# A change to a kernel

A Trainium2 kernel in Tile for eight cores. Each change is traced through the code before it is run; then its result is given, and at the end why.

## The inputs

From the reference program:

~~~python
kernel_name = 'mk_flamingo_gated_d1_seqx_r8_c1f298'
~~~

The reference program's inputs, by name, type and shape, before any split over the cores:

~~~text
x: bfloat16 [32, 64, 256]
ctx_2048: bfloat16 [32, 64, 256]
g_xattn: bfloat16 [1]
g_ffn: bfloat16 [1]
L0_xattn_Wq: bfloat16 [256, 256]
L0_xattn_bq: bfloat16 [256]
L0_xattn_Wkv: bfloat16 [256, 512]
L0_xattn_bkv: bfloat16 [512]
L0_xattn_Wp: bfloat16 [256, 256]
L0_xattn_bp: bfloat16 [256]
L0_ffn_router_weight: bfloat16 [8, 256]
L0_ffn_gate_up_proj: bfloat16 [8, 352, 256]
L0_ffn_down_proj: bfloat16 [8, 256, 176]
L0_ffn_sh_gate_w: bfloat16 [704, 256]
L0_ffn_sh_up_w: bfloat16 [704, 256]
L0_ffn_sh_down_w: bfloat16 [256, 704]
L0_ffn_shared_gate_w: bfloat16 [1, 256]
~~~

## The kernel

This version passes the check below.

~~~python
import numpy as np
import concourse.bass as bass
from concourse import mybir
from concourse.kernels.custom_comms.mesh import tile_mesh_allgather_device, tile_mesh_alltoall_device
AF = mybir.ActivationFunctionType
ALU = mybir.AluOpType
AX = mybir.AxisListType
ENG = mybir.EngineType
F32 = mybir.dt.float32
F16 = mybir.dt.float16
BF = mybir.dt.bfloat16
GROUPS = [list(range(8))]
CORE = ("core_a", "core_b", "hbm")
MAGIC = 12582912.0
NT = 16
LEAD = 7
def input_shard_spec():
    return {
        "L0_xattn_Wq": (None, CORE),
        "L0_xattn_bq": (CORE,),
    }
def kernel(tc, ins, outs):
    nc = tc.nc
    x = ins["x"][:, :, :].rearrange("b s d -> (b s) d")
    ctx = ins["ctx_2048"][:, :, :].rearrange("b s d -> (b s) d")
    out = outs[0][:, :, :].rearrange("b s d -> (b s) d")
    Wq, bq = ins["L0_xattn_Wq"], ins["L0_xattn_bq"]
    Wkv, bkv = ins["L0_xattn_Wkv"], ins["L0_xattn_bkv"]
    Wp, bp = ins["L0_xattn_Wp"], ins["L0_xattn_bp"]
    rw, gup, dwn = ins["L0_ffn_router_weight"], ins["L0_ffn_gate_up_proj"], ins["L0_ffn_down_proj"]
    sg, su, sd = ins["L0_ffn_sh_gate_w"], ins["L0_ffn_sh_up_w"], ins["L0_ffn_sh_down_w"]
    sgw = ins["L0_ffn_shared_gate_w"]
    pid = nc.partition_id()
    cst_np = np.zeros((128, 257), np.float32)
    cst_np[:, 0:128] = np.eye(128)
    for h in range(2):
        for d in range(16):
            cst_np[h * 16 + d, 128 + h * 32 + d] = 1.0
    cst_np[64:, 256] = 255.0
    cst_d = nc.inline_tensor(cst_np, name="cst_c")
    ind_np = np.zeros((9, 2176), np.float16)
    for f in range(2112):
        ind_np[min(f // 176, 8), f] = 1.0
    ind_d = nc.inline_tensor(ind_np, name="ind_c")
    dd = nc.dram_tensor("down_cols", [256, 2176], BF)
    with (
        tc.sbuf_pool(name="const", bufs=1) as cp,
        tc.sbuf_pool(name="work", bufs=2) as wp,
        tc.sbuf_pool(name="epool", bufs=11) as ep,
        tc.psum_pool(name="ps1", bufs=2) as ps1,
        tc.psum_pool(name="ps2", bufs=3) as ps2,
        tc.psum_pool(name="ps3", bufs=1) as ps3,
    ):
        ctxT = cp.tile([128, 2, 2048], BF, name="ctxT")
        xT = cp.tile([128, 2, 2048], BF, name="xT")
        sqT = cp.tile([128, 2, 2048], BF, name="sqT")
        wkv = cp.tile([128, 2, 64], BF, name="wkv")
        bkv_s = cp.tile([128, 64], BF, name="bkv_s")
        wq = cp.tile([128, 2, 32], BF, name="wq")
        cst = cp.tile([128, 257], F32, name="cst")
        bqb = cp.tile([128, 32], BF, name="bqb")
        gts = cp.tile([128, 2], BF, name="gts")
        bpb = cp.tile([128, 256], BF, name="bpb")
        wps = cp.tile([128, 2, 256], BF, name="wps")
        rws = cp.tile([9, 256], BF, name="rws")
        xown = cp.tile([128, 2, 256], BF, name="xown")
        wgT = cp.tile([128, 2, 2112], BF, name="wgT")
        wuT = cp.tile([128, 2, 2112], BF, name="wuT")
        dT = cp.tile([128, 17, 256], BF, name="dT")
        ind = cp.tile([9, 17, 128], F16, name="ind")
        ident = cst[:, 0:128]
        nc.vector.memset(bkv_s[:], 0.0)
        def tr(eng, dst, src, r0, r1):
            eng.dma_start_transpose(out=dst[:, :, r0:r1], in_=src[r0:r1, :])
        tbl = cp.tile([1, 1], F32, name="tbl")
        nc.vector.memset(tbl[:], 0.0)
        xh = cp.tile([128, 2, 256], BF, name="xh")
        tr(nc.sync, ctxT, ctx, 0, 512)
        with nc.allow_non_contiguous_dma(reason="column slices of the kv weights"):
            for p in range(2):
                nc.scalar.dma_start(
                    out=wkv[:, :, p * 32 : p * 32 + 32],
                    in_=Wkv[:, bass.ds(pid * 32 + p * 256, 32)].rearrange("(k p) n -> p k n", p=128),
                )
            nc.scalar.dma_start(
                out=bkv_s[0:1, :],
                in_=bkv[:].rearrange("(p n) -> p n", p=2)[:, bass.ds(pid * 32, 32)].unsqueeze(0),
            )
        nc.scalar.activation(tbl[:], tbl[:], AF.Sqrt)
        nc.gpsimd.dma_start(out=wq[:], in_=Wq[:, :].rearrange("(k p) n -> p k n", p=128))
        nc.gpsimd.dma_start(out=xh[:], in_=x[0:256, :].rearrange("(t p) d -> p t d", p=128))
        nc.gpsimd.dma_start(out=cst[:], in_=cst_d[:, :])
        nc.gpsimd.dma_start(out=bqb[:], in_=bq[:].partition_broadcast(128))
        tr(nc.sync, xT, x, 0, 256)
        tr(nc.sync, ctxT, ctx, 512, 1024)
        tr(nc.sync, ctxT, ctx, 1024, 1536)
        tr(nc.sync, ctxT, ctx, 1536, 2048)
        tr(nc.sync, xT, x, 256, 1024)
        tr(nc.sync, xT, x, 1024, 2048)
        nc.sync.dma_start(out=gts[:, 0:1], in_=ins["g_xattn"][:].partition_broadcast(128))
        nc.sync.dma_start(out=gts[:, 1:2], in_=ins["g_ffn"][:].partition_broadcast(128))
        nc.sync.dma_start(out=rws[0:8, :], in_=rw[:, :])
        nc.sync.dma_start(out=rws[8:9, :], in_=sgw[:, :])
        nc.sync.dma_start(out=ind[:], in_=ind_d[:, :].rearrange("e (c r) -> e c r", r=128))
        nc.sync.dma_start(out=bpb[:], in_=bp[:].partition_broadcast(128))
        nc.sync.dma_start(out=wps[:], in_=Wp[:, :].rearrange("(k p) n -> p k n", p=128))
        for g in range(2):
            nc.sync.dma_start(out=xown[:, g, :], in_=x[bass.ds(pid * 128 + g * 1024, 128), :])
        nc.sync.dma_start(
            out=dd[:, 0:1408].rearrange("h (e i) -> h e i", e=8), in_=dwn[:, :, :].rearrange("e h i -> h e i")
        )
        nc.sync.dma_start(out=dd[:, 1408:2112], in_=sd[:, :])
        nc.sync.dma_start(out=dd[:, 2112:2176], in_=sd[:, 0:64])
        for e in range(8):
            nc.sync.dma_start_transpose(out=wgT[:, :, e * 176 : (e + 1) * 176], in_=gup[e, 0:176, :])
            nc.sync.dma_start_transpose(out=wuT[:, :, e * 176 : (e + 1) * 176], in_=gup[e, 176:352, :])
        nc.sync.dma_start_transpose(out=wgT[:, :, 1408:2112], in_=sg[:, :])
        nc.sync.dma_start_transpose(out=wuT[:, :, 1408:2112], in_=su[:, :])
        nc.sync.dma_start_transpose(out=dT[:], in_=dd[:, :])
        zer = cp.tile([128, 512], BF, name="zer")
        nc.vector.memset(zer[:], 0.0)
        sel0 = cp.tile([128, 128], BF, name="sel0")
        nc.vector.memset(sel0[:], 0.0)
        nc.vector.memset(sel0[0:1, :], 1.0)
        ones32 = cp.tile([32, 128], F32, name="ones32")
        nc.vector.memset(ones32[:], 1.0)
        o256 = cp.tile([128, 128], BF, name="o256")
        nc.vector.memset(o256[:], 1.0 / 256.0)
        k1024 = cp.tile([128, 1], F16, name="k1024")
        nc.vector.memset(k1024[:], 1024.0)
        one16 = cp.tile([128, 1], BF, name="one16")
        nc.vector.memset(one16[:], 1.0 / 256.0)
        mhalf = cp.tile([128, NT], F32, name="mhalf")
        nc.vector.memset(mhalf[:], -0.5)
        Kn = cp.tile([128, NT, 2, 64], BF, name="Kn")
        Qn = cp.tile([128, NT, 2, 64], BF, name="Qn")
        nc.gpsimd.memset(Kn[:, :, :, 50:64], 0.0)
        nc.gpsimd.memset(Kn[:, :, :, 48:50], 1.0)
        nc.gpsimd.memset(Qn[:, :, :, 48:64], 0.0)
        Vst = cp.tile([128, NT, 128], F16, name="Vst")
        nc.gpsimd.memset(Vst[:, :, 64:128], 1.0)
        for h in range(2):
            nc.gpsimd.memset(Vst[:, :, h * 32 + 16 : h * 32 + 32], 0.0)
        identb = cp.tile([128, 128], BF, name="identb")
        bq4 = cp.tile([128, 32], F32, name="bq4")
        wc = cp.tile([128, 2, 32], F32, name="wc")
        wch = cp.tile([128, 2, 2, 33], BF, name="wch")
        cms = cp.tile([128, 32], F32, name="cms")
        nc.vector.memset(wch[:, 0, :, 32:33], 1.0 / 256.0)
        nc.vector.memset(wch[:, 1, :, 32:33], 0.0)
        KT = cp.tile([128, 2048], BF, name="KT")
        ks = cp.tile([128, NT, 64], F32, name="ks")
        rs = cp.tile([128, NT], F32, name="rs")
        qs = cp.tile([128, NT, 34], F32, name="qs")
        QT1 = cp.tile([128, 2048], BF, name="QT1")
        QT2 = cp.tile([128, 2048], BF, name="QT2")
        svc = cp.tile([128, 2], F32, name="svc")
        vof = cp.tile([128, 1], F32, name="vof")
        tg = cp.tile([128, 2], F32, name="tg")
        rwT = cp.tile([128, 2, 9], F32, name="rwT")
        osend = [cp.tile([128, 8, 18], F32, name=f"osend{g}") for g in range(2)]
        orecv = [cp.tile([128, 8, 18], F32, name=f"orecv{g}") for g in range(2)]
        def quant(src, dst, n, order, name, te):
            sh = [128, n, 2, 16]
            lo_at, hi2_at = (16, 32) if order == "k" else (32, 16)
            am, sc, ri = (cp.tile([128, n, 2], F32, name=f"{v}{name}") for v in ("am", "sc", "ri"))
            qi, qh = (cp.tile(sh, F32, name=f"{v}{name}") for v in ("qi", "qh"))
            nc.vector.tensor_reduce(am[:], src, AX.X, ALU.max, apply_absolute_value=True)
            yield
            nc.vector.tensor_scalar(sc[:], am[:], 1.0 / 127.0, 1e-8, ALU.mult, ALU.max)
            yield
            nc.vector.reciprocal(ri[:], sc[:])
            yield
            te.tensor_tensor(qi[:], src, ri[:].unsqueeze(3).to_broadcast(sh), ALU.mult)
            yield
            nc.vector.tensor_scalar(qi[:], qi[:], MAGIC, MAGIC + 127.0, ALU.add, ALU.min)
            yield
            nc.vector.tensor_scalar(qi[:], qi[:], MAGIC - 127.0, MAGIC, ALU.max, ALU.subtract)
            yield
            hi = dst[:, :, :, 0:16]
            scb = sc[:].unsqueeze(3).to_broadcast(sh)
            if te is nc.vector:
                nc.vector.tensor_tensor(hi, qi[:], scb, ALU.mult)
            te.tensor_tensor(qh[:], qi[:], scb, ALU.mult)
            yield
            if te is not nc.vector:
                nc.scalar.copy(hi, qh[:])
                yield
            te.tensor_tensor(dst[:, :, :, lo_at : lo_at + 16], qh[:], hi, ALU.subtract)
            nc.scalar.copy(dst[:, :, :, hi2_at : hi2_at + 16], hi)
            yield
        def run(*gens, steps=None):
            gens = list(gens)
            n = 0
            while gens and (steps is None or n < steps):
                for g in list(gens):
                    try:
                        next(g)
                    except StopIteration:
                        gens.remove(g)
                n += 1
        V = {}
        def k_proj(q):
            pool, tag = (ps1, "s1") if q < 2 else (ps2, "s2")
            kv = pool.tile([128, 4, 64], F32, tag=tag, name="kvp")
            for j in range(4):
                t = q * 4 + j
                for k in range(2):
                    nc.tensor.matmul(
                        kv[:, j, :], ctxT[:, k, t * 128 : (t + 1) * 128], wkv[:, k, :], start=(k == 0), stop=False
                    )
                nc.tensor.matmul(kv[:, j, :], sel0[:], bkv_s[:], start=False, stop=True)
            nc.scalar.copy(ks[:, q * 4 : q * 4 + 4, :], kv[:])
        def k_quant(q):
            src = ks[:, q * 4 : q * 4 + 4, 0:32].rearrange("p t (h d) -> p t h d", h=2)
            return quant(src, Kn[:, q * 4 : q * 4 + 4, :, :], 4, "k", f"k{q}", nc.vector)
        def k_trans(q):
            tp = ps2.tile([128, 512], BF, tag="s2", name="ktp")
            for j in range(4):
                nc.tensor.transpose(
                    tp[:, j * 128 : (j + 1) * 128], Kn[:, q * 4 + j, :, :].rearrange("p h c -> p (h c)"), identb[:]
                )
            nc.scalar.copy(KT[:, q * 512 : (q + 1) * 512], tp[:])
        def squares(t0, n):
            c = slice(t0 * 128, (t0 + n) * 128)
            if t0 == 2:
                nc.gpsimd.tensor_tensor(sqT[:, :, c], xT[:, :, c], xT[:, :, c], ALU.mult)
            else:
                nc.scalar.activation(sqT[:, :, c], xT[:, :, c], AF.Square)
        def q_proj(t0, n):
            qp = ps2.tile([128, n, 34], F32, tag="s2", name="qp")
            for j in range(n):
                c = slice((t0 + j) * 128, (t0 + j + 1) * 128)
                for k in range(2):
                    for s in range(2):
                        nc.tensor.matmul(
                            qp[:, j, 0:33],
                            xT[:, k, c],
                            wch[:, s, k, :],
                            start=(k == 0 and s == 0),
                            stop=(k == 1 and s == 1),
                        )
            for j in range(n):
                c = slice((t0 + j) * 128, (t0 + j + 1) * 128)
                for k in range(2):
                    nc.tensor.matmul(qp[:, j, 33:34], sqT[:, k, c], one16[:], start=(k == 0), stop=(k == 1))
            nc.scalar.copy(qs[:, t0 : t0 + n, :], qp[:])
        def q_norm(t0, n):
            te = nc.gpsimd
            sl = slice(t0, t0 + n)
            m2 = cp.tile([128, n], F32, name=f"m2{t0}")
            v = cp.tile([128, n], F32, name=f"v{t0}")
            mean = qs[:, sl, 32]
            te.tensor_tensor(m2[:], mean, mean, ALU.mult)
            te.tensor_tensor(v[:], qs[:, sl, 33], m2[:], ALU.subtract)
            te.tensor_scalar(v[:], v[:], 0.0, 1e-5, ALU.max, ALU.add)
            nc.scalar.activation(m2[:], v[:], AF.Sqrt)
            yield
            nc.vector.reciprocal(rs[:, sl], m2[:])
            q = cp.tile([128, n, 32], F32, name=f"qn{t0}")
            te.tensor_tensor(q[:], qs[:, sl, 0:32], rs[:, sl].unsqueeze(2).to_broadcast([128, n, 32]), ALU.mult)
            te.tensor_tensor(q[:], q[:], bq4[:].unsqueeze(1).to_broadcast([128, n, 32]), ALU.add)
            yield
            src = q[:].rearrange("p t (h d) -> p t h d", h=2)
            yield from quant(src, Qn[:, sl, :, :], n, "q", f"q{t0}", te)
        def q_stats():
            st = cp.tile([128, 2, 6], F32, name="qst")
            mv = cp.tile([128, 2, 2], F32, name="qmv")
            nc.vector.bn_stats(st[:, 0, :], xh[:, 0, :])
            yield
            nc.vector.bn_stats(st[:, 1, :], xh[:, 1, :])
            yield
            for j in range(2):
                nc.vector.bn_aggr(mv[:, j, :], st[:, j, :])
            yield
            ve = cp.tile([128, 2], F32, name="qve")
            nc.vector.tensor_scalar(ve[:], mv[:, :, 1], 1e-5, None, ALU.add)
            nc.gpsimd.tensor_tensor(rs[:, 0:2], ve[:], mhalf[:, 0:2], ALU.pow)
            yield
        def q_weights(cm):
            nc.vector.tensor_copy(cms[:], cm[:])
            yield
            nc.vector.tensor_tensor(wc[:], wq[:], cms[:].unsqueeze(1).to_broadcast([128, 2, 32]), ALU.subtract)
            yield
            nc.vector.tensor_scalar(wc[:], wc[:], 0.25, None, ALU.mult)
            yield
            nc.vector.tensor_copy(wch[:, 0, :, 0:32], wc[:])
            yield
            nc.vector.tensor_tensor(wch[:, 1, :, 0:32], wc[:], wch[:, 0, :, 0:32], ALU.subtract)
            yield
        def q_first():
            qp = ps2.tile([128, 2, 32], F32, tag="s2", name="qp0")
            for j in range(2):
                c = slice(j * 128, (j + 1) * 128)
                for k in range(2):
                    for w in range(2):
                        nc.tensor.matmul(
                            qp[:, j, :],
                            xT[:, k, c],
                            wch[:, w, k, 0:32],
                            start=(k == 0 and w == 0),
                            stop=(k == 1 and w == 1),
                        )
            q = cp.tile([128, 2, 32], F32, name="qn0")
            V["q0"] = (qp, q)
        def q_first_quant():
            qp, q = V["q0"]
            for j in range(2):
                nc.vector.scalar_tensor_tensor(q[:, j, :], qp[:, j, :], rs[:, j : j + 1], bq4[:], ALU.mult, ALU.add)
            yield
            src = q[:].rearrange("p t (h d) -> p t h d", h=2)
            yield from quant(src, Qn[:, 0:2, :, :], 2, "q", "q0", nc.vector)
        def q_trans(t0, n):
            tp = ps2.tile([128, n * 128], BF, tag="s2", name="qtp")
            for j in range(n):
                nc.tensor.transpose(
                    tp[:, j * 128 : (j + 1) * 128], Qn[:, t0 + j, :, :].rearrange("p h c -> p (h c)"), identb[:]
                )
            nc.scalar.copy(QT1[:, t0 * 128 : (t0 + n) * 128], tp[:])
        def v_scale(part):
            if part == 0:
                V["vam"] = vam = cp.tile([128, 32], F32, name="vam")
                nc.vector.tensor_reduce(
                    vam[:], ks[:, :, 32:64].rearrange("p t c -> p c t"), AX.X, ALU.max, apply_absolute_value=True
                )
                return
            vam = V["vam"]
            vp = ps3.tile([128, 512], F32, tag="acc", name="vp")
            nc.tensor.transpose(vp[0:32, 0:128], vam[:], ident)
            V["vp"] = vp
        def v_bcast(part):
            if part == 1:
                vp2 = ps3.tile([128, 512], F32, tag="acc", name="vp2")
                nc.tensor.matmul(vp2[:, 0:32], ones32[:], V["dg"][:], start=True, stop=True)
                nc.tensor.matmul(vp2[:, 32:33], cst[0:32, 128:256], V["sv"][:], start=True, stop=True)
                V["rvb"] = rvb = cp.tile([128, 33], F32, name="rvb")
                nc.scalar.copy(rvb[:], vp2[:, 0:33])
                return
            V["sv"] = sv = cp.tile([32, 1], F32, name="sv")
            nc.vector.tensor_reduce(sv[:], V["vp"][0:32, 0:128], AX.X, ALU.max)
            nc.vector.tensor_scalar(sv[:], sv[:], 1.0 / 127.0, 1e-8, ALU.mult, ALU.max)
            rv = cp.tile([32, 1], F32, name="rv")
            nc.vector.reciprocal(rv[:], sv[:])
            dg = cp.tile([32, 32], F32, name="dg")
            nc.vector.tensor_scalar(dg[:], cst[0:32, 0:32], rv[:], None, ALU.mult)
            V["dg"] = dg
        def v_scaled():
            rvb = V["rvb"]
            vq = cp.tile([128, NT, 32], F32, name="vq")
            nc.gpsimd.tensor_tensor(
                vq[:], ks[:, :, 32:64], rvb[:, 0:32].unsqueeze(1).to_broadcast([128, NT, 32]), ALU.mult
            )
            nc.gpsimd.tensor_tensor(svc[:, 0:1], rvb[:, 32:33], cst[:, 256:257], ALU.add)
            nc.gpsimd.tensor_scalar(svc[:, 1:2], rvb[:, 32:33], -1.0, 0.0, ALU.mult, ALU.add)
            V["vq"] = vq
        def v_round():
            vq = V["vq"]
            nc.vector.tensor_scalar(vq[:], vq[:], MAGIC, MAGIC + 127.0, ALU.add, ALU.min)
            for h in range(2):
                nc.vector.tensor_scalar(
                    Vst[:, :, h * 32 : h * 32 + 16],
                    vq[:, :, h * 16 : h * 16 + 16],
                    MAGIC - 127.0,
                    MAGIC,
                    ALU.max,
                    ALU.subtract,
                )
        def v_sum():
            vsp = ps3.tile([128, 512], F32, tag="acc", name="vsp")
            for t in range(NT):
                nc.tensor.matmul(vsp[:, 0:1], Vst[:, t, :], k1024[:], start=(t == 0), stop=(t == NT - 1))
            nc.scalar.activation(vof[:], vsp[:, 0:1], AF.Identity, scale=svc[:, 1:2])
        mp, nm, Et, Rt, acc, accs = {}, {}, {}, {}, {}, {}
        S1 = {}
        def scores(i):
            t, kc = i // 4, i % 4
            S1[i] = s = ps1.tile([128, 2, 512], F32, tag="s1", name="s1")
            for h in range(2):
                nc.tensor.matmul(
                    s[:, h, :],
                    QT1[64 * h : 64 * h + 64, t * 128 : (t + 1) * 128],
                    KT[64 * h : 64 * h + 64, kc * 512 : (kc + 1) * 512],
                    start=True,
                    stop=True,
                )
        def row_max(i):
            t, kc = i // 4, i % 4
            if kc == 0:
                mp[t] = wp.tile([128, 4, 2], F32, name="mp")
            nc.vector.tensor_reduce(mp[t][:, kc, :], S1[i][:], AX.X, ALU.max)
            if kc == 3:
                nm[t] = wp.tile([128, 2], F32, name="nm")
                nc.vector.tensor_reduce(nm[t][:], mp[t][:].rearrange("p k h -> p h k"), AX.X, ALU.max, negate=True)
        def neg_max(t):
            nc.gpsimd.tensor_copy(Qn[:, t, :, 48:49], nm[t][:].unsqueeze(2))
            nc.gpsimd.tensor_tensor(Qn[:, t, :, 49:50], nm[t][:].unsqueeze(2), Qn[:, t, :, 48:49], ALU.subtract)
        def q2_trans(t):
            tp = ps3.tile([128, 128], BF, tag="acc", name="q2p")
            nc.tensor.transpose(tp[:], Qn[:, t, :, :].rearrange("p h c -> p (h c)"), identb[:])
            nc.scalar.copy(QT2[:, t * 128 : (t + 1) * 128], tp[:])
        def scores_t(j):
            tj, kj = j // 4, j % 4
            Et[j] = ep.tile([128, 2, 4, 128], F16, name="E")
            s2 = [ps2.tile([128, 4, 128], F32, tag="s2", name="s2") for _ in range(2)]
            for a in range(4):
                kt = kj * 4 + a
                for h in range(2):
                    nc.tensor.matmul(
                        s2[h][:, a, :],
                        KT[64 * h : 64 * h + 64, kt * 128 : (kt + 1) * 128],
                        QT2[64 * h : 64 * h + 64, tj * 128 : (tj + 1) * 128],
                        start=True,
                        stop=True,
                    )
            for h in range(2):
                nc.scalar.activation(Et[j][:, h, :, :], s2[h][:], AF.Exp)
            Rt[j] = ep.tile([128, 2, 4, 128], F16, name="R")
            eng = nc.vector if j >= 57 else nc.gpsimd
            eng.tensor_scalar(
                Rt[j][:].rearrange("p h a q -> p (h a q)"),
                Et[j][:].rearrange("p h a q -> p (h a q)"),
                255.0,
                1024.0,
                ALU.mult,
                ALU.add,
            )
        def values(js):
            for j in js:
                tj, kj = j // 4, j % 4
                if kj == 0:
                    acc[tj] = ps3.tile([128, 128], F32, tag="acc", name="acc")
                for a in range(4):
                    kt = kj * 4 + a
                    for m in range(4):
                        src = (Rt if m < 2 else Et)[j][:, m % 2, a, :]
                        nc.tensor.matmul(
                            acc[tj][32 * m : 32 * m + 32, :],
                            Vst[:, kt, 32 * m : 32 * m + 32],
                            src,
                            start=(kt == 0),
                            stop=(kt == NT - 1),
                            skip_group_check=True,
                        )
        def drain(t):
            accs[t] = wp.tile([128, 128], F32, name="accs")
            if t < 13:
                nc.scalar.activation(accs[t][:], acc[t][:], AF.Identity, bias=vof[:], scale=svc[:, 0:1])
            else:
                nc.vector.tensor_scalar(accs[t][:], acc[t][:], svc[:, 0:1], vof[:], ALU.mult, ALU.add)
        def out_trans(t):
            pool, tag = (ps3, "acc") if t < 12 else (ps2, "s2")
            op = pool.tile([128, 128], F32, tag=tag, name="op")
            nc.tensor.transpose(op[:], accs[t][:], ident)
            accs[t] = op
        def out_send(t):
            op4 = accs[t][:].rearrange("p (g c) -> p g c", c=32)
            o = osend[t // 8]
            copy = nc.scalar.copy if t < 12 else nc.vector.tensor_copy
            copy(o[:, t % 8, 0:16].bitcast(BF).rearrange("p (h d) -> p h d", h=2), op4[:, 0:2, 0:16])
            copy(o[:, t % 8, 16:18], op4[:, 2:4, 0])
        def exchange(g):
            tile_mesh_alltoall_device(tc, orecv[g][:], osend[g][:], replica_groups=GROUPS)
        F = [{}, {}]
        def fps(g):
            return ps1 if g == 0 else ps2
        def ftag(g):
            return "s1" if g == 0 else "s2"
        def warm(n):
            w = ps1.tile([128, 512], F32, tag="s1", name="warm")
            for _ in range(n):
                nc.tensor.matmul(w[:], zer[:, 0:128], zer[:], start=True, stop=True)
        def f_bias(g):
            F[g]["xb"] = xb = cp.tile([128, 256], F32, name=f"xb{g}")
            nc.vector.scalar_tensor_tensor(xb[:], bpb[:], tg[:, 0:1], xown[:, g, :], ALU.mult, ALU.add)
        def f_onorm(g):
            rz = wp.tile([128, 8, 2], F32, name="rz")
            F[g]["on"] = on = wp.tile([128, 8, 32], BF, name="on")
            nc.vector.reciprocal(rz[:], orecv[g][:, :, 16:18])
            nc.vector.tensor_tensor(
                on[:].rearrange("p r (h d) -> p r h d", h=2),
                orecv[g][:, :, 0:16].bitcast(BF).rearrange("p r (h d) -> p r h d", h=2),
                rz[:].unsqueeze(3).to_broadcast([128, 8, 2, 16]),
                ALU.mult,
            )
        def f_proj(g):
            on = F[g]["on"]
            tp = ps2.tile([128, 2, 128], BF, tag="s2", name="otp")
            for k in range(2):
                nc.tensor.transpose(tp[:, k, :], on[:].rearrange("p r c -> p (r c)")[:, k * 128 : (k + 1) * 128], identb[:])
            oT = wp.tile([128, 2, 128], BF, name="oT")
            (nc.scalar.copy if g == 0 else nc.vector.tensor_copy)(oT[:], tp[:])
            F[g]["oT"] = oT
        def f_wp(g):
            oT = F[g]["oT"]
            y = ps2.tile([128, 256], F32, tag="s2", name="y")
            for k in range(2):
                nc.tensor.matmul(y[:], oT[:, k, :], wps[:, k, :], start=(k == 0), stop=(k == 1))
            if g == 0:
                ys = cp.tile([128, 256], F32, name="ys")
                nc.scalar.copy(ys[:], y[:])
                y = ys
            F[g]["y"] = y
        def f_resid(g):
            F[g]["x1"] = x1 = cp.tile([128, 256], F32, name=f"x1{g}")
            nc.vector.scalar_tensor_tensor(x1[:], F[g]["y"][:], tg[:, 0:1], F[g]["xb"][:], ALU.mult, ALU.add)
            st2 = wp.tile([128, 6], F32, name="st2")
            F[g]["mv2"] = mv2 = wp.tile([128, 2], F32, name="mv2")
            nc.vector.bn_stats(st2[:], x1[:])
            nc.vector.bn_aggr(mv2[:], st2[:])
            F[g]["rstd"] = rstd = wp.tile([128, 1], F32, name="rstd")
            ve = wp.tile([128, 1], F32, name="ve")
            nc.vector.tensor_scalar(ve[:], mv2[:, 1:2], 1e-5, None, ALU.add)
            nc.gpsimd.tensor_tensor(rstd[:], ve[:], mhalf[:, 0:1], ALU.pow)
        def f_norm(g):
            F[g]["xc"] = xc = wp.tile([128, 256], F32, name="xc")
            nc.vector.tensor_scalar(xc[:], F[g]["x1"][:], F[g]["mv2"][:, 0:1], F[g]["rstd"][:], ALU.subtract, ALU.mult)
        def f_xt(g):
            xp = ps2.tile([128, 2, 128], F32, tag="s2", name="xp")
            for k in range(2):
                nc.tensor.transpose(xp[:, k, :], F[g]["xc"][:, k * 128 : (k + 1) * 128], ident)
            F[g]["xnT"] = xnT = cp.tile([128, 2, 128], BF, name=f"xnT{g}")
            F[g]["xf"] = xf = wp.tile([128, 2, 128], F32, name="xf")
            nc.scalar.copy(xnT[:], xp[:])
            (nc.scalar.copy if g == 0 else nc.vector.tensor_copy)(xf[:], xp[:])
        def f_route(g):
            xf = F[g]["xf"]
            lg = fps(g).tile([128, 9], F32, tag=ftag(g), name="lg")
            for k in range(2):
                nc.tensor.matmul(lg[:], xf[:, k, :], rwT[:, k, :], start=(k == 0), stop=(k == 1))
            F[g]["ls"] = ls = wp.tile([128, 9], F32, name="ls")
            nc.vector.tensor_copy(ls[:], lg[:])
            F[g]["m8"] = m8 = wp.tile([128, 8], F32, name="m8")
            nc.vector.max(m8[:], ls[:, 0:8])
            td2 = wp.tile([128, 2], F32, name="td2")
            nc.vector.tensor_tensor(td2[:, 0:1], m8[:, 0:1], m8[:, 1:2], ALU.subtract)
            nc.vector.tensor_copy(td2[:, 1:2], ls[:, 8:9])
            F[g]["th"] = th = wp.tile([128, 2], F32, name="th")
            nc.scalar.activation(th[:], td2[:], AF.Tanh, scale=0.5)
        def f_combine(g):
            ls, m8, th = F[g]["ls"], F[g]["m8"], F[g]["th"]
            u2 = wp.tile([128, 1], F32, name="u2")
            nc.vector.tensor_scalar(u2[:], th[:, 0:1], -0.5, 0.5, ALU.mult, ALU.add)
            F[g]["cb"] = cb = cp.tile([128, 9], F32, name=f"cb{g}")
            c2 = wp.tile([128, 8], F32, name="c2")
            nc.vector.tensor_scalar(cb[:, 0:8], ls[:, 0:8], m8[:, 1:2], u2[:], ALU.is_ge, ALU.mult)
            nc.vector.tensor_scalar(c2[:], ls[:, 0:8], m8[:, 0:1], th[:, 0:1], ALU.is_ge, ALU.mult)
            nc.vector.tensor_tensor(cb[:, 0:8], cb[:, 0:8], c2[:], ALU.add)
            nc.vector.tensor_scalar(cb[:, 8:9], th[:, 1:2], 0.5, 0.5, ALU.mult, ALU.add)
        def chunks(b):
            return range(4 * b, min(4 * b + 4, 17))
        def rows(c):
            return 128 if c < 16 else 64
        def f_cbt(g):
            tp = fps(g).tile([9, 128], F32, tag=ftag(g), name="cbp")
            nc.tensor.transpose(tp[:], F[g]["cb"][:], ident)
            F[g]["cbT"] = cbT = cp.tile([9, 128], F16, name=f"cbT{g}")
            nc.vector.tensor_copy(cbT[:], tp[:])
            F[g]["cbS"] = cp.tile([128, 17, 128], F16, name=f"cbS{g}")
        def f_cbs(g, b, copy):
            p = ps2.tile([128, 4, 128], F32, tag="s2", name="cbb")
            cs = chunks(b)
            pr = rows(cs[0])
            for i, c in enumerate(cs):
                nc.tensor.matmul(p[0:pr, i, :], ind[:, c, 0:pr], F[g]["cbT"][:], start=True, stop=True)
            copy(F[g]["cbS"][0:pr, cs[0] : cs[-1] + 1, :], p[0:pr, 0 : len(cs), :])
        def f_gates(g, b):
            F[g]["G", b] = G = ps1.tile([128, 2, 4, 128], F32, tag="s1", name="G")
            for i, c in enumerate(chunks(b)):
                pr = rows(c)
                for u, w in ((0, wgT), (1, wuT)):
                    for k in range(2):
                        nc.tensor.matmul(
                            G[0:pr, u, i, :],
                            w[:, k, c * 128 : c * 128 + pr],
                            F[g]["xnT"][:, k, :],
                            start=(k == 0),
                            stop=(k == 1),
                        )
        def f_act(g, b):
            G, cs = F[g]["G", b], chunks(b)
            n, pr = len(cs), rows(cs[0])
            sl = wp.tile([128, 4, 128], F32, name="sl")
            nc.scalar.activation(sl[0:pr, 0:n, :], G[0:pr, 0, 0:n, :], AF.Silu)
            F[g]["h1", b] = h1 = wp.tile([128, 4, 128], BF, name="h1")
            nc.vector.tensor_tensor(h1[0:pr, 0:n, :], sl[0:pr, 0:n, :], G[0:pr, 1, 0:n, :], ALU.mult)
        def f_comb(g, b):
            cs = chunks(b)
            n, pr = len(cs), rows(cs[0])
            F[g]["hT", b] = hT = wp.tile([128, 4, 128], BF, name="hT")
            nc.vector.tensor_tensor(
                hT[0:pr, 0:n, :], F[g]["h1", b][0:pr, 0:n, :], F[g]["cbS"][0:pr, cs[0] : cs[-1] + 1, :], ALU.mult
            )
        def f_down(g, b):
            if b == 0:
                F[g]["z"] = ps3.tile([128, 256], F32, tag="acc", name="z")
            for i, c in enumerate(chunks(b)):
                pr = rows(c)
                nc.tensor.matmul(
                    F[g]["z"][:], F[g]["hT", b][0:pr, i, :], dT[0:pr, c, :], start=(c == 0), stop=(c == 16)
                )
        def f_out(g):
            F[g]["fo"] = fo = cp.tile([128, 256], BF, name=f"fo{g}")
            nc.vector.scalar_tensor_tensor(fo[:], F[g]["z"][:], tg[:, 1:2], F[g]["x1"][:], ALU.mult, ALU.add)
        def f_store(g):
            fa = cp.tile([128, 8, 256], BF, name=f"fa{g}")
            tile_mesh_allgather_device(tc, fa[:], F[g]["fo"][:], "R p f -> S p R f", replica_groups=GROUPS)
            nc.sync.dma_start(
                out=out[g * 1024 : (g + 1) * 1024, :].rearrange("(r p) d -> p r d", p=128), in_=fa[:]
            )
        with tc.manual_schedule(engines={ENG.PE, ENG.Activation, ENG.DVE, ENG.Pool}):
            wz = ps2.tile([128, 512], F32, tag="s2", name="wz")
            for _ in range(8):
                nc.tensor.matmul(wz[:], zer[:, 0:128], zer[:], start=True, stop=True)
            cm = ps3.tile([128, 32], F32, tag="acc", name="cm")
            for k in range(2):
                nc.tensor.matmul(cm[:], o256[:], wq[:, k, :], start=(k == 0), stop=(k == 1))
            run(q_weights(cm), q_stats())
            nc.gpsimd.tensor_copy(identb[:], ident)
            nc.vector.tensor_scalar(bq4[:], bqb[:], 0.25, None, ALU.mult)
            kq = [k_quant(q) for q in range(4)]
            k_proj(0)
            q_first()
            k_proj(1)
            k_proj(2)
            qq0 = q_first_quant()
            run(kq[0], steps=2)
            run(kq[0], qq0)
            k_trans(0)
            q_trans(0, 2)
            k_proj(3)
            scores(0)
            squares(2, 6)
            run(kq[1], kq[2])
            k_trans(1)
            scores(1)
            k_trans(2)
            q_proj(2, 6)
            row_max(0)
            run(kq[3], steps=5)
            qq1 = q_norm(2, 6)
            run(qq1, steps=1)
            row_max(1)
            scores(2)
            run(kq[3])
            k_trans(3)
            squares(8, 8)
            run(qq1, steps=1)
            row_max(2)
            scores(3)
            run(qq1, steps=4)
            q_proj(8, 8)
            qq2 = q_norm(8, 8)
            run(qq2, steps=1)
            nc.scalar.activation(tg[:], gts[:], AF.Tanh)
            row_max(3)
            pv_at, drain_at, op_at = {}, {}, {}
            for t in range(NT):
                p = {13: 66, 14: 68, 15: 70}.get(t, 4 * t + 15)
                pv_at[p] = [4 * t, 4 * t + 1]
                pv_at[p + 1] = [4 * t + 2, 4 * t + 3]
                drain_at[p + 1] = t
                op_at[{13: 68, 14: 70, 15: 71}.get(t, p + 3)] = t
            q2_at = {4 * t + 5: t for t in range(NT)}
            for i in range(4, 72):
                if i < 64:
                    scores(i)
                if i >= 4 and i % 4 == 0 and (i - 4) // 4 < NT:
                    neg_max((i - 4) // 4)
                if i < 64:
                    row_max(i)
                if i == 4:
                    run(qq1, steps=3)
                    v_scale(0)
                    run(qq2, steps=1)
                if i == 5:
                    run(qq1)
                if i == 6:
                    v_scale(1)
                    v_bcast(0)
                if i == 7:
                    q_trans(2, 2)
                    v_bcast(1)
                    v_scaled()
                if i == 8:
                    run(qq2, steps=4)
                if i == 9:
                    v_round()
                if i == 10:
                    run(qq2, steps=3)
                if i == 11:
                    v_sum()
                if i == 12:
                    run(qq2)
                if i == 13:
                    q_trans(4, 4)
                if i in (22, 30, 38, 46):
                    q_trans(8 + (i - 22) // 4, 2)
                if i == 64:
                    rp = ps2.tile([128, 2, 16], BF, tag="s2", name="rp")
                    for k in range(2):
                        nc.tensor.transpose(rp[:, k, 0:9], rws[:, k * 128 : (k + 1) * 128], identb[0:9, 0:9])
                    nc.vector.tensor_copy(rwT[:], rp[:, :, 0:9])
                if 0 <= i - LEAD < 64:
                    scores_t(i - LEAD)
                if i in pv_at:
                    values(pv_at[i])
                if i in drain_at:
                    drain(drain_at[i])
                if i in q2_at:
                    q2_trans(q2_at[i])
                if i in op_at:
                    out_trans(op_at[i])
                    out_send(op_at[i])
                    if op_at[i] % 8 == 7:
                        exchange(op_at[i] // 8)
                if i == 53:
                    f_onorm(0)
                if i == 55:
                    f_proj(0)
                    f_bias(0)
                if i == 56:
                    f_wp(0)
                if i == 57:
                    f_resid(0)
                if i == 60:
                    f_norm(0)
                if i == 62:
                    f_xt(0)
                if i == 65:
                    f_bias(1)
                    f_route(0)
                if i == 67:
                    f_combine(0)
                if i == 69:
                    f_cbt(0)
            f_gates(0, 0)
            f_gates(0, 1)
            for b in range(5):
                f_cbs(0, b, nc.vector.tensor_copy)
                f_act(0, b)
                f_comb(0, b)
                if b + 2 < 5:
                    f_gates(0, b + 2)
                if b >= 1:
                    f_down(0, b - 1)
            f_down(0, 4)
            f_onorm(1)
            f_proj(1)
            f_out(0)
            f_wp(1)
            warm(2)
            f_resid(1)
            f_store(0)
            warm(3)
            f_norm(1)
            f_xt(1)
            warm(1)
            f_route(1)
            f_gates(1, 0)
            f_gates(1, 1)
            f_combine(1)
            f_act(1, 0)
            f_act(1, 1)
            f_cbt(1)
            f_cbs(1, 0, nc.scalar.copy)
            f_cbs(1, 1, nc.scalar.copy)
            f_comb(1, 0)
            f_gates(1, 2)
            f_down(1, 0)
            f_act(1, 2)
            f_comb(1, 1)
            f_gates(1, 3)
            f_cbs(1, 2, nc.scalar.copy)
            f_down(1, 1)
            f_act(1, 3)
            f_cbs(1, 3, nc.scalar.copy)
            f_comb(1, 2)
            f_gates(1, 4)
            f_cbs(1, 4, nc.scalar.copy)
            f_down(1, 2)
            f_act(1, 4)
            f_comb(1, 3)
            f_down(1, 3)
            f_comb(1, 4)
            f_down(1, 4)
            f_out(1)
            f_store(1)
~~~

## The check

Each version is built for the chip and then run in the instruction-level simulator with its race detector on. The run must end, and the outputs must be finite and agree with the reference within bounds. A version can fail by a data race, a semaphore race, a deadlock, NaN or inf, wrong values, a read of memory that it has not written, or a refusal by the build. The simulator fills memory that was never written with NaN and refuses most reads of bytes that still belong to an earlier tile. Tile gives a tile its slot at its first write; tiles of one tag take their slots in the order in which the code first writes them, while other ready work may be reordered; a deadlock over slots is found when the kernel is built.

## Change 1, to the kernel above

~~~diff
--- before.py
+++ after.py
@@ -395,7 +395,8 @@
             nc.gpsimd.tensor_copy(Qn[:, t, :, 48:49], nm[t][:].unsqueeze(2))
             nc.gpsimd.tensor_tensor(Qn[:, t, :, 49:50], nm[t][:].unsqueeze(2), Qn[:, t, :, 48:49], ALU.subtract)
         def q2_trans(t):
-            tp = ps3.tile([128, 128], BF, tag="acc", name="q2p")
+            pool, tag = (ps3, "acc") if t < 15 else (ps1, "s1")
+            tp = pool.tile([128, 128], BF, tag=tag, name="q2p")
             nc.tensor.transpose(tp[:], Qn[:, t, :, :].rearrange("p h c -> p (h c)"), identb[:])
             nc.scalar.copy(QT2[:, t * 128 : (t + 1) * 128], tp[:])
         def scores_t(j):
@@ -443,12 +444,12 @@
                         )
         def drain(t):
             accs[t] = wp.tile([128, 128], F32, name="accs")
-            if t < 13:
+            if t < 12:
                 nc.scalar.activation(accs[t][:], acc[t][:], AF.Identity, bias=vof[:], scale=svc[:, 0:1])
             else:
                 nc.vector.tensor_scalar(accs[t][:], acc[t][:], svc[:, 0:1], vof[:], ALU.mult, ALU.add)
         def out_trans(t):
-            pool, tag = (ps3, "acc") if t < 12 else (ps2, "s2")
+            pool, tag = (ps3, "acc") if t < 12 else (ps1, "s1")
             op = pool.tile([128, 128], F32, tag=tag, name="op")
             nc.tensor.transpose(op[:], accs[t][:], ident)
             accs[t] = op
@@ -512,15 +513,21 @@
             nc.vector.tensor_scalar(ve[:], mv2[:, 1:2], 1e-5, None, ALU.add)
             nc.gpsimd.tensor_tensor(rstd[:], ve[:], mhalf[:, 0:1], ALU.pow)
         def f_norm(g):
+            F[g]["xcb"] = xcb = wp.tile([128, 256], BF, name="xcb")
             F[g]["xc"] = xc = wp.tile([128, 256], F32, name="xc")
-            nc.vector.tensor_scalar(xc[:], F[g]["x1"][:], F[g]["mv2"][:, 0:1], F[g]["rstd"][:], ALU.subtract, ALU.mult)
+            for o in (xcb, xc):
+                nc.vector.tensor_scalar(o[:], F[g]["x1"][:], F[g]["mv2"][:, 0:1], F[g]["rstd"][:], ALU.subtract, ALU.mult)
         def f_xt(g):
+            xb = ps2.tile([128, 2, 128], BF, tag="s2", name="xbp")
+            for k in range(2):
+                nc.tensor.transpose(xb[:, k, :], F[g]["xcb"][:, k * 128 : (k + 1) * 128], identb[:])
+            F[g]["xnT"] = xnT = cp.tile([128, 2, 128], BF, name=f"xnT{g}")
+            nc.scalar.copy(xnT[:], xb[:])
+        def f_xft(g):
             xp = ps2.tile([128, 2, 128], F32, tag="s2", name="xp")
             for k in range(2):
                 nc.tensor.transpose(xp[:, k, :], F[g]["xc"][:, k * 128 : (k + 1) * 128], ident)
-            F[g]["xnT"] = xnT = cp.tile([128, 2, 128], BF, name=f"xnT{g}")
             F[g]["xf"] = xf = wp.tile([128, 2, 128], F32, name="xf")
-            nc.scalar.copy(xnT[:], xp[:])
             (nc.scalar.copy if g == 0 else nc.vector.tensor_copy)(xf[:], xp[:])
         def f_route(g):
             xf = F[g]["xf"]
@@ -534,6 +541,9 @@
             td2 = wp.tile([128, 2], F32, name="td2")
             nc.vector.tensor_tensor(td2[:, 0:1], m8[:, 0:1], m8[:, 1:2], ALU.subtract)
             nc.vector.tensor_copy(td2[:, 1:2], ls[:, 8:9])
+            F[g]["td2"] = td2
+        def f_tanh(g):
+            td2 = F[g]["td2"]
             F[g]["th"] = th = wp.tile([128, 2], F32, name="th")
             nc.scalar.activation(th[:], td2[:], AF.Tanh, scale=0.5)
         def f_combine(g):
@@ -555,22 +565,27 @@
             nc.tensor.transpose(tp[:], F[g]["cb"][:], ident)
             F[g]["cbT"] = cbT = cp.tile([9, 128], F16, name=f"cbT{g}")
             nc.vector.tensor_copy(cbT[:], tp[:])
-            F[g]["cbS"] = cp.tile([128, 17, 128], F16, name=f"cbS{g}")
+            F[g]["cbS"] = cp.tile([128, 17, 128], F16, name="cbS")
         def f_cbs(g, b, copy):
-            p = ps2.tile([128, 4, 128], F32, tag="s2", name="cbb")
+            p = fps(g).tile([128, 4, 128], F32, tag=ftag(g), name="cbb")
             cs = chunks(b)
             pr = rows(cs[0])
             for i, c in enumerate(cs):
                 nc.tensor.matmul(p[0:pr, i, :], ind[:, c, 0:pr], F[g]["cbT"][:], start=True, stop=True)
             copy(F[g]["cbS"][0:pr, cs[0] : cs[-1] + 1, :], p[0:pr, 0 : len(cs), :])
         def f_gates(g, b):
-            F[g]["G", b] = G = ps1.tile([128, 2, 4, 128], F32, tag="s1", name="G")
+            if g == 0 and b == 2:
+                G = [ps2.tile([128, 4, 128], F32, tag="s2", name="G2") for _ in range(2)]
+            else:
+                G2 = ps1.tile([128, 2, 4, 128], F32, tag="s1", name="G")
+                G = [G2[:, u, :, :] for u in range(2)]
+            F[g]["G", b] = G
             for i, c in enumerate(chunks(b)):
                 pr = rows(c)
                 for u, w in ((0, wgT), (1, wuT)):
                     for k in range(2):
                         nc.tensor.matmul(
-                            G[0:pr, u, i, :],
+                            G[u][0:pr, i, :],
                             w[:, k, c * 128 : c * 128 + pr],
                             F[g]["xnT"][:, k, :],
                             start=(k == 0),
@@ -580,13 +595,13 @@
             G, cs = F[g]["G", b], chunks(b)
             n, pr = len(cs), rows(cs[0])
             sl = wp.tile([128, 4, 128], F32, name="sl")
-            nc.scalar.activation(sl[0:pr, 0:n, :], G[0:pr, 0, 0:n, :], AF.Silu)
-            F[g]["h1", b] = h1 = wp.tile([128, 4, 128], BF, name="h1")
-            nc.vector.tensor_tensor(h1[0:pr, 0:n, :], sl[0:pr, 0:n, :], G[0:pr, 1, 0:n, :], ALU.mult)
+            nc.scalar.activation(sl[0:pr, 0:n, :], G[0][0:pr, 0:n, :], AF.Silu)
+            F[g]["h1", b] = h1 = cp.tile([128, 4, 128], BF, name=f"h1{b}")
+            nc.vector.tensor_tensor(h1[0:pr, 0:n, :], sl[0:pr, 0:n, :], G[1][0:pr, 0:n, :], ALU.mult)
         def f_comb(g, b):
             cs = chunks(b)
             n, pr = len(cs), rows(cs[0])
-            F[g]["hT", b] = hT = wp.tile([128, 4, 128], BF, name="hT")
+            F[g]["hT", b] = hT = cp.tile([128, 4, 128], BF, name=f"hT{b}")
             nc.vector.tensor_tensor(
                 hT[0:pr, 0:n, :], F[g]["h1", b][0:pr, 0:n, :], F[g]["cbS"][0:pr, cs[0] : cs[-1] + 1, :], ALU.mult
             )
@@ -655,11 +670,13 @@
             row_max(3)
             pv_at, drain_at, op_at = {}, {}, {}
             for t in range(NT):
-                p = {13: 66, 14: 68, 15: 70}.get(t, 4 * t + 15)
+                p = {13: 65, 14: 67, 15: 69}.get(t, 4 * t + 15)
                 pv_at[p] = [4 * t, 4 * t + 1]
                 pv_at[p + 1] = [4 * t + 2, 4 * t + 3]
                 drain_at[p + 1] = t
-                op_at[{13: 68, 14: 70, 15: 71}.get(t, p + 3)] = t
+                op_at[{12: 65, 13: 67, 14: 69, 15: 71}.get(t, p + 3)] = t
+            pv_at[69], pv_at[70], pv_at[71] = [60], [61], [62, 63]
+            drain_at[71] = drain_at.pop(70)
             q2_at = {4 * t + 5: t for t in range(NT)}
             for i in range(4, 72):
                 if i < 64:
@@ -726,62 +743,77 @@
                     f_norm(0)
                 if i == 62:
                     f_xt(0)
-                if i == 65:
+                    f_xft(0)
+                if i == 64:
                     f_bias(1)
                     f_route(0)
-                if i == 67:
+                if i == 66:
+                    f_tanh(0)
                     f_combine(0)
-                if i == 69:
+                if i == 68:
                     f_cbt(0)
-            f_gates(0, 0)
+                if i in (69, 70):
+                    for b in range(0, 3) if i == 69 else range(3, 5):
+                        f_cbs(0, b, nc.vector.tensor_copy)
+                if i == 70:
+                    f_gates(0, 0)
             f_gates(0, 1)
-            for b in range(5):
-                f_cbs(0, b, nc.vector.tensor_copy)
-                f_act(0, b)
-                f_comb(0, b)
-                if b + 2 < 5:
-                    f_gates(0, b + 2)
-                if b >= 1:
-                    f_down(0, b - 1)
-            f_down(0, 4)
+            f_gates(0, 2)
+            f_act(0, 0)
+            f_comb(0, 0)
+            f_gates(0, 3)
+            f_act(0, 1)
+            f_comb(0, 1)
+            f_gates(0, 4)
+            f_act(0, 2)
+            f_comb(0, 2)
+            f_down(0, 0)
+            f_down(0, 1)
+            f_act(0, 3)
+            f_comb(0, 3)
             f_onorm(1)
             f_proj(1)
+            f_act(0, 4)
+            f_comb(0, 4)
+            f_down(0, 2)
+            f_wp(1)
+            f_down(0, 3)
+            f_resid(1)
+            f_down(0, 4)
             f_out(0)
-            f_wp(1)
-            warm(2)
-            f_resid(1)
             f_store(0)
+            f_norm(1)
             warm(3)
-            f_norm(1)
             f_xt(1)
-            warm(1)
+            f_xft(1)
+            f_gates(1, 0)
             f_route(1)
-            f_gates(1, 0)
             f_gates(1, 1)
+            f_act(1, 0)
+            f_tanh(1)
             f_combine(1)
-            f_act(1, 0)
             f_act(1, 1)
             f_cbt(1)
+            f_gates(1, 2)
+            f_act(1, 2)
             f_cbs(1, 0, nc.scalar.copy)
             f_cbs(1, 1, nc.scalar.copy)
             f_comb(1, 0)
-            f_gates(1, 2)
+            f_gates(1, 3)
+            f_comb(1, 1)
+            f_act(1, 3)
+            f_cbs(1, 2, nc.scalar.copy)
             f_down(1, 0)
-            f_act(1, 2)
-            f_comb(1, 1)
-            f_gates(1, 3)
-            f_cbs(1, 2, nc.scalar.copy)
-            f_down(1, 1)
-            f_act(1, 3)
-            f_cbs(1, 3, nc.scalar.copy)
             f_comb(1, 2)
             f_gates(1, 4)
+            f_act(1, 4)
+            f_cbs(1, 3, nc.scalar.copy)
             f_cbs(1, 4, nc.scalar.copy)
+            f_down(1, 1)
+            f_comb(1, 3)
             f_down(1, 2)
-            f_act(1, 4)
-            f_comb(1, 3)
+            f_comb(1, 4)
             f_down(1, 3)
-            f_comb(1, 4)
             f_down(1, 4)
             f_out(1)
             f_store(1)
~~~

### Trace

1. Hunks in order. `q2_trans`: t=15 goes to ps1/"s1". `drain`: t=12 moves to VectorE. `out_trans`: t>=12 moves from ps2 to ps1. `f_norm` writes a second tile `xcb` (BF). `f_xt` is split into a BF transpose giving `xnT` and `f_xft`, an F32 transpose giving `xf`. `f_tanh` is split off `f_route`. `cbS` uses one name for both g. `f_cbs` uses ps1 for g=0. `f_gates(0,2)` takes two ps2 tiles. `h1` and `hT` move to `cp`, one tag per b. `pv_at`, `drain_at` and `op_at` are rescheduled. The tail is reordered.

2. Schedule dictionaries by hand. t=12: p=63, values at 63 and 64, drain 64, op 65. t=13: values 65 and 66, drain 66, op 67. t=14: values 67 and 68, drain 68, op 69. t=15: first 69 and 70, then overwritten to [60], [61], [62, 63] at 69, 70, 71. `drain_at[71] = drain_at.pop(70)` moves 15. op is 71. t=11: values 59 and 60, op 62. No keys collide, all 64 j values are used once, and `range(4, 72)` includes 71.

3. Does each `values(j)` come after `scores_t(j)`, issued at j+7? j=52,53: issued 59,60, used 65. j=57: 64, used 67. j=60: 67, used 69. j=61: 68, used 70. j=63: 70, used 71. Yes. At 71 the order inside the iteration is values, drain, out_trans, out_send, exchange(1), so `accs[15]` is written before it is transposed.

4. E and R have 11 slots each. The worst steady point is i=4t+15, where `scores_t(4t+8)` comes before `values(4t)`: nine live. At 65, j=52..58 are live; at 67, 56..60. Eleven suffice.

5. ps3 has one slot. acc12 is live at 63-64, acc13 at 65-66, acc14 at 67-68, acc15 at 69-71. Would q2_trans(15) at i=65 fall inside acc13? It would: acc13 opens in that iteration and its drain is at 66. The branch `(ps3, "acc") if t < 15 else (ps1, "s1")` takes it out. q2_trans(14) at 61 and out_trans(11) at 62 fall between drain(11) at 60 and acc12 at 63. out_trans(12) at 65 would also collide, and its ps1 choice avoids that. QT2 for t=15 is ready at 65, before `scores_t(60)` at 67; `neg_max(15)` is at 64.

6. ps1 has two slots of two banks. The last S1 is read by row_max(63). Then lg (64), q2p and op12 (65), op13 (67), cbp (68), op14 and three cbb (69), two cbb (70): each has its reader immediately after it in code order. G(0,0) at 70 stays live; op15 at 71 takes the other slot and is read by `out_send(15)`. `f_gates(0,1)` then takes op15's slot. `f_gates(0,3)` follows `f_act(0,0)`, and `f_gates(0,4)` follows `f_act(0,1)`. `warm(3)` and `f_gates(1,0)` follow `f_act(0,4)`. For g=1, gates 2 follows act 0 and act 1; gates 3 follows act 2; gates 4 follows act 3. No slot waits on a later instruction.

7. ps2 has three slots. `f_gates(0,2)` holds two until `f_act(0,2)`; nothing else in ps2 is written between. Scores_t pairs finished at 70. otp(1) comes after act 2. y(1) lives from f_wp(1) to f_resid(1) with only ps3 writes between. xbp, xp, lg, cbp and cbb are each read at once.

8. ps3 in the tail: z(0) is first written by `f_down(0, 0)`, after drain(15). f_out(0) reads it before `f_down(1, 0)`. Downs run in order 0..4 for each g, so `start=(c == 0)` and `stop=(c == 16)` bracket one group alone in its bank. Each down follows its comb: for g=0, comb 2 then down 0,1; comb 4 then down 2,3,4. For g=1, down 3 follows comb 3 and down 4 follows comb 4.

9. Shape handling of G. `G2[:, u, :, :]` leaves [128,4,128], and `G[u][0:pr, i, :]` matches both forms. The ps2 pair is 2048 bytes each, one bank per tile. ScalarE reads G[0] and VectorE reads G[1], in different banks, so the PSUM collision the Trainium skill's PSUM page describes does not arise.

10. Shared slots in `cp` with bufs=1. Can cbS(1) overwrite cbS(0) early? Its first write is in `f_cbs(1, 0)`, after every `f_comb(0, b)`, and the slot's release depends on those readers. h1 by b: the g=0 reader f_comb(0,b) precedes f_act(1,b). hT by b: f_down(0,b) precedes f_comb(1,b). The distinct tags also remove any two-buffer limit where comb runs ahead of down. Chunk 16 writes and reads only 64 rows in cbS, h1 and hT, and reads only 64 rows of dT, so no unwritten row is read.

11. Routing inputs. rwT is written in the `i == 64` block, earlier in the iteration than `f_route(0)`. xf is written at 62. td2 is stored in F and read at 66 by `f_tanh(0)`, before `f_combine(0)`; cbT is at 68 and cbS at 69. For g=1, f_tanh follows f_route and precedes f_combine. td2, ls, m8 and th have two buffers, one per g. `f_bias(1)` at 64 needs only bpb, tg and xown, loaded at the start.

12. The new BF path: `xcb` is written by the same tensor_scalar with BF output, and transposed against `identb` (BF) into a BF PSUM tile. Input and output dtypes agree, the counts are even and the starts are 256 bytes apart. The PSUM page's paired half-word rule leaves every element in place. Values equal rounding after the transpose; routing still uses F32.

13. drain(12) on VectorE has one PSUM tensor input and [P,1] F32 scalars: legal, with vof ready since i=11. out_send for t>=12 already used VectorE.

14. SBUF growth: xcb +1024, cbS -4352, h1 +3072, hT +3072, net 2816 bytes. A rough sum (const about 135.5 KB, E/R 45 KB, work about 16 KB) gives about 197 KB before and 200 KB after, against about 212,800: over 12 KB spare. Scratch inside the mesh helpers is not shown.

15. Collectives: exchange(1), then f_onorm(1), then f_store(0), f_store(1). The same order holds on all cores with separate destinations. Work on the g=0 FFN now sits around f_onorm(1), which only waits for orecv[1]; exchange(1) was issued earlier and needs nothing from that work.

16. Weighing: no fault was found. The riskiest access is q2p(15) beside the live acc13, closed by the ps1 choice at t=15; next is the two-tile G2 hold in ps2, closed by `f_act(0, 2)` before `f_proj(1)`. The forecast is a pass, with residual risk in the unseen comms helpers.

Verdict before the run: it passes the check (chance of passing: 88 in 100).

### Result

The version passed the check.

## Why change 1 passed

A near version deadlocked:

~~~text
concourse.bass_interp.DeadlockException: Deadlock detected!
Tile h1_3489 (needed by I-3490, InstTensorTensor from kernel.py::600) is waiting for a slot of tag 'h1' (without tag= or offset=, a tile's tag is its name) of pool 'work' (bufs=2); all of that tag's slots are held by h1_3449, h1_3463.
If the tiles on a line above must be live at the same time, raise bufs= for their tag or give some of them another tag.
Core 0, ins I-3504, InstTensorTensor from kernel.py::605 deadlocked waiting for instruction I-3490, InstTensorTensor from kernel.py::600 to start in instruction I-3504
[cut]
~~~

From that version to this one:

~~~diff
--- before.py
+++ after.py
@@ -566,5 +566,5 @@
             F[g]["cbT"] = cbT = cp.tile([9, 128], F16, name=f"cbT{g}")
             nc.vector.tensor_copy(cbT[:], tp[:])
-            F[g]["cbS"] = cp.tile([128, 17, 128], F16, name=f"cbS{g}")
+            F[g]["cbS"] = cp.tile([128, 17, 128], F16, name="cbS")
         def f_cbs(g, b, copy):
             p = fps(g).tile([128, 4, 128], F32, tag=ftag(g), name="cbb")
@@ -597,10 +597,10 @@
             sl = wp.tile([128, 4, 128], F32, name="sl")
             nc.scalar.activation(sl[0:pr, 0:n, :], G[0][0:pr, 0:n, :], AF.Silu)
-            F[g]["h1", b] = h1 = wp.tile([128, 4, 128], BF, name="h1")
+            F[g]["h1", b] = h1 = cp.tile([128, 4, 128], BF, name=f"h1{b}")
             nc.vector.tensor_tensor(h1[0:pr, 0:n, :], sl[0:pr, 0:n, :], G[1][0:pr, 0:n, :], ALU.mult)
         def f_comb(g, b):
             cs = chunks(b)
             n, pr = len(cs), rows(cs[0])
-            F[g]["hT", b] = hT = cp.tile([128, 4, 128], BF, name=f"hT{b}{g}")
+            F[g]["hT", b] = hT = cp.tile([128, 4, 128], BF, name=f"hT{b}")
             nc.vector.tensor_tensor(
                 hT[0:pr, 0:n, :], F[g]["h1", b][0:pr, 0:n, :], F[g]["cbS"][0:pr, cs[0] : cs[-1] + 1, :], ALU.mult
~~~

The risky place is the g=1 tail. There `f_act(1, 0)`, `f_act(1, 1)` and `f_act(1, 2)` all come before `f_comb(1, 0)`, so three `h1` tiles are live together. PE, Activation, DVE and Pool run in written order under `tc.manual_schedule`.

The near version used `wp.tile(..., name="h1")`, with two slots. Its message fits: `h1_3489` waits while `h1_3449` and `h1_3463` hold both slots. I-3504, an InstTensorTensor at the near version's comb line, waits for I-3490, the third tile's first write. The only read that frees the first tile is `f_comb(1, 0)`, the first comb written after `f_act(1, 2)`; that is I-3504, behind I-3490 on the same engine.

The passing line is `cp.tile([128, 4, 128], BF, name=f"h1{b}")`. It gives each b its own tag. One slot per tag is enough, because `f_comb(0, b)` is written before `f_act(1, b)`.

The kernel before the change kept two slots safely: it placed `f_comb(1, 0)` before `f_act(1, 2)`, and `f_comb(1, 1)` before `f_act(1, 3)`.

The shared `hT{b}` and `cbS` tags are safe by order too: `f_down(0, b)` precedes `f_comb(1, b)`, and every `f_comb(0, b)` precedes `f_cbs(1, 0)`.

The deciding rule, that a tag's tiles cannot exceed its slots while the releasing read stands later in a fixed order, comes from the message and the code.

On a chip. No chip run of this version is shown, and a pass in the simulator leaves that open.

The trace in hindsight. The forecast was right. Step 10 decided it by checking reuse of `h1`, `hT` and `cbS` across g. It stopped short of the count that mattered: its "two-buffer limit where comb runs ahead of down" concerns `hT`. The limit the near version met was `h1`, where three acts run ahead of the first g=1 comb. Step 16 likewise ranked q2p(15) and the G2 hold as riskiest.

Step 11 is false in a detail. It says `f_bias(1)` needs "only bpb, tg and xown, loaded at the start", but `tg` is computed by `nc.scalar.activation(tg[:], gts[:], AF.Tanh)` before the loop; the conclusion stands.

Steps 14 and 15 leave the mesh helpers unseen. The pass settles that doubt for the checker.

To carry over. When a tail under manual scheduling is reordered so producers run further ahead of consumers, count for each tag the tiles written before the first releasing read, and compare that with its slots.
